# A change to a kernel

A Trainium2 kernel in Tile for eight cores. Each change is traced through the code before it is run; then its result is given, and at the end why.

## The inputs

From the reference program:

~~~python
kernel_name = 'mk_sandwich_d1_jaxref_r4_0dc602'
_drawn_inputs = setup_float32
def setup_float32(seed: int=0):
    np.random.seed(seed)
    _w = jnp.asarray
    def _L0_attn_setup():
        import jax, jax.numpy as jnp
        import numpy as np
        D_MODEL = 256
        NUM_HEADS = 16
        D_K = D_MODEL // NUM_HEADS
        B, S = (4, 512)
        key = jax.random.key(0)
        k1, k2, k3 = jax.random.split(key, 3)
        x = jax.random.normal(k1, (B, S, D_MODEL), dtype=jnp.float32)
        w_qkv = jax.random.normal(k2, (3, NUM_HEADS, D_K, D_MODEL), dtype=jnp.float32) / np.sqrt(D_MODEL)
        w_o = jax.random.normal(k3, (D_MODEL, D_MODEL), dtype=jnp.float32) / np.sqrt(D_MODEL)
        return {'x': x, 'w_qkv': w_qkv, 'w_o': w_o}
    _L0_attn_in = _L0_attn_setup()
    def _L0_ffn_setup():
        import jax, jax.numpy as jnp
        import numpy as np
        D_MODEL, D_FF, RANK = (256, 1024, 64)
        B, S = (4, 1024)
        key = jax.random.key(0)
        ks = jax.random.split(key, 7)
        return {'x': jax.random.normal(ks[0], (B, S, D_MODEL), dtype=jnp.float32), 'U1': jax.random.normal(ks[1], (D_MODEL, RANK), dtype=jnp.float32) * 0.02, 'V1': jax.random.normal(ks[2], (RANK, D_FF), dtype=jnp.float32) * 0.02, 'b1': jnp.zeros((D_FF,), dtype=jnp.float32), 'U2': jax.random.normal(ks[3], (D_FF, RANK), dtype=jnp.float32) * 0.02, 'V2': jax.random.normal(ks[4], (RANK, D_MODEL), dtype=jnp.float32) * 0.02, 'b2': jnp.zeros((D_MODEL,), dtype=jnp.float32)}
    _L0_ffn_in = _L0_ffn_setup()
    _d = {'L0_attn_x': _L0_attn_in['x'], 'L0_attn_w_qkv': _L0_attn_in['w_qkv'], 'L0_attn_w_o': _L0_attn_in['w_o'], 'L0_ffn_U1': _L0_ffn_in['U1'], 'L0_ffn_V1': _L0_ffn_in['V1'], 'L0_ffn_b1': _L0_ffn_in['b1'], 'L0_ffn_U2': _L0_ffn_in['U2'], 'L0_ffn_V2': _L0_ffn_in['V2'], 'L0_ffn_b2': _L0_ffn_in['b2']}
    _x0 = _d['L0_attn_x']
    _d['L0_attn_x'] = jax.random.normal(jax.random.fold_in(jax.random.key(0), 1), (8, 1024, 256), dtype=_x0.dtype)
    del _x0
    return _d
def setup_float32(seed=0):
    import zlib
    import numpy as np
    out = dict(_drawn_inputs(seed))
    spreads = {'L0_ffn_b1': (0.0, 0.1), 'L0_ffn_b2': (0.0, 0.1)}
    factors = {'L0_ffn_U1': 3.59, 'L0_ffn_V1': 3.605}
    for name, (base, spread) in spreads.items():
        noise = np.random.default_rng([zlib.crc32(name.encode()), seed]).standard_normal(out[name].shape)
        drawn = base * np.exp(spread * noise) if base else spread * noise
        out[name] = jnp.asarray(drawn.astype(out[name].dtype))
    for name, factor in factors.items():
        out[name] = (out[name] * factor).astype(out[name].dtype)
    return out
def setup_inputs():
    return {k: jnp.asarray(v).astype(jnp.bfloat16) for k, v in setup_float32(0).items()}
~~~

## The kernel

This version passes the check below.

~~~python
from concourse import mybir
import concourse.bass as bass
from concourse.masks import make_identity
FP = mybir.dt.float32
BF = mybir.dt.bfloat16
AF = mybir.ActivationFunctionType
ALU = mybir.AluOpType
EPS = 1e-5
NCH = 4
CW = 256
def input_shard_spec():
    return {"L0_attn_x": (("core_a", "core_b", "hbm"), None, None)}
def kernel(tc, ins, outs):
    nc = tc.nc
    out = outs[0]
    x_d = ins["L0_attn_x"][0].rearrange("(c t p) m -> c p t m", c=NCH, p=128)
    wqkv_d = ins["L0_attn_w_qkv"].rearrange("q h k m -> (q h k) m").rearrange("(r p) m -> p r m", p=128)
    with tc.sbuf_pool(name="const", bufs=1) as cp, \
         tc.sbuf_pool(name="work", bufs=2) as wp, \
         tc.sbuf_pool(name="ptp", bufs=8) as ptp, \
         tc.psum_pool(name="scp", bufs=3) as scp, \
         tc.psum_pool(name="avp", bufs=1) as avp, \
         tc.psum_pool(name="msp", bufs=1) as msp:
        xs = [cp.tile([128, 2, 256], BF, name=f"x{c}") for c in range(NCH)]
        wq_sb = cp.tile([128, 6, 256], BF, name="wq_sb")
        wo_sb = cp.tile([128, 2, 256], BF, name="wo_sb")
        u1 = cp.tile([128, 2, 64], BF, name="u1")
        v1 = cp.tile([65, 1024], BF, name="v1")
        u2 = cp.tile([128, 8, 64], BF, name="u2")
        v2 = cp.tile([65, 256], BF, name="v2")
        nc.sync.dma_start(out=xs[0][:], in_=x_d[0])
        nc.scalar.dma_start(out=wq_sb[:], in_=wqkv_d)
        for c in range(1, NCH):
            nc.sync.dma_start(out=xs[c][:], in_=x_d[c])
        nc.sync.dma_start(out=wo_sb[:], in_=ins["L0_attn_w_o"].rearrange("(r p) d -> p r d", p=128))
        nc.sync.dma_start(out=u1[:], in_=ins["L0_ffn_U1"].rearrange("(c p) r -> p c r", p=128))
        nc.sync.dma_start(out=v1[0:64, :], in_=ins["L0_ffn_V1"][:, :])
        nc.sync.dma_start(out=v1[64:65, :], in_=ins["L0_ffn_b1"][:].unsqueeze(0))
        nc.sync.dma_start(out=u2[:], in_=ins["L0_ffn_U2"].rearrange("(c p) r -> p c r", p=128))
        nc.sync.dma_start(out=v2[0:64, :], in_=ins["L0_ffn_V2"][:, :])
        nc.sync.dma_start(out=v2[64:65, :], in_=ins["L0_ffn_b2"][:].unsqueeze(0))
        warm = cp.tile([128, 512], BF, name="warm")
        nc.vector.memset(warm[:], 0.0)
        ident = cp.tile([128, 128], BF, name="ident")
        make_identity(nc, ident[:])
        nhalf = cp.tile([128, 2], FP, name="nhalf")
        nc.gpsimd.memset(nhalf[:], -0.5)
        wqk = cp.tile([128, 2, 4, 2, 4, 32], BF, name="wqk")
        nc.gpsimd.memset(wqk[:], 0.0)
        wv = cp.tile([128, 2, 256], BF, name="wv")
        woT = cp.tile([128, 2, 256], BF, name="woT")
        va = cp.tile([128, 8, 16, 17], BF, name="va")
        nc.gpsimd.memset(va[:], 1.0)
        xT = [cp.tile([128, 2, CW], BF, name=f"xT{c}") for c in range(NCH)]
        qT = [cp.tile([128, 4, CW], BF, name=f"qT{c}") for c in range(NCH)]
        kT = [cp.tile([128, 4, CW], BF, name=f"kT{c}") for c in range(NCH)]
        x1 = [cp.tile([128, 2, 256], FP, name=f"x1_{c}") for c in range(NCH)]
        nmr = [cp.tile([128, 2], FP, name=f"nmr{c}") for c in range(NCH)]
        res = [cp.tile([128, 2, 256], BF, name=f"res{c}") for c in range(NCH)]
        pT1 = [cp.tile([65, CW], BF, name=f"pT1_{c}") for c in range(NCH)]
        qf = [cp.tile([65, CW], BF, name=f"qf_{c}") for c in range(NCH)]
        for c in range(NCH):
            nc.gpsimd.memset(pT1[c][64:65, :], 1.0)
            nc.gpsimd.memset(qf[c][64:65, :], 1.0)
        every = [cp.tile([128, 8, 512], BF, name=f"ev{c}") for c in range(NCH)]
        def stats(src, tag):
            st = wp.tile([128, 2, 6], FP, name="st" + tag)
            mv = wp.tile([128, 2, 2], FP, name="mv" + tag)
            ve = wp.tile([128, 2], FP, name="ve" + tag)
            rs = wp.tile([128, 2], FP, name="rs" + tag)
            for t in range(2):
                nc.vector.bn_stats(st[:, t, :], src[t])
                nc.vector.bn_aggr(mv[:, t, :], st[:, t, :])
            nc.vector.tensor_scalar(ve[:], mv[:, :, 1], EPS, None, op0=ALU.add)
            nc.gpsimd.tensor_tensor(rs[:], ve[:], nhalf[:], op=ALU.pow)
            return mv, rs
        def ln_T(src, dst, tag):
            mv, rs = stats(src, tag)
            xn = wp.tile([128, 2, 256], BF, name="xn" + tag)
            for t in range(2):
                nc.vector.tensor_scalar(xn[:, t, :], src[t], mv[:, t, 0:1], rs[:, t:t + 1],
                                        op0=ALU.subtract, op1=ALU.mult)
            yield
            ps = msp.tile([128, 2, 256], BF, name="ms")
            for mc in range(2):
                for t in range(2):
                    nc.tensor.transpose(ps[:, mc, t * 128:(t + 1) * 128], xn[:, t, mc * 128:(mc + 1) * 128], ident[:])
            nc.vector.tensor_copy(dst[:], ps[:])
            yield
        def wtrans(r):
            ps = scp.tile([128, 2, 1024], BF, name="sc")[:, 0, 0:256].rearrange("p (c d) -> p c d", c=2)
            for mc in range(2):
                nc.tensor.transpose(ps[:, mc, :], wq_sb[:, r, mc * 128:(mc + 1) * 128], ident[:])
            if r < 4:
                qk, half = r // 2, r % 2
                dst = wqk[:, qk, half * 2:half * 2 + 2, :, :, 0:16].rearrange("p i c s d -> p (c s) i d")
                src = ps.rearrange("p c (s i d) -> p (c s) i d", i=2, d=16)
            else:
                dst = wv[:, :, (r - 4) * 128:(r - 3) * 128]
                src = ps
            if r % 2 == 0:
                nc.scalar.copy(dst, src)
            else:
                nc.vector.tensor_copy(dst, src)
        def prep(c):
            yield from ln_T([xs[c][:, t, :] for t in range(2)], xT[c], "a")
            n = 0
            for qk, dst in ((0, qT[c]), (1, kT[c])):
                big = scp.tile([128, 4, CW], FP, name="sc") if c == 0 else None
                for hp in range(2):
                    ps = big[:, hp * 2:hp * 2 + 2, :] if c == 0 else msp.tile([128, 2, CW], FP, name="ms")[:]
                    for t in range(2):
                        T = hp * 2 + t
                        for mc in range(2):
                            nc.tensor.matmul(ps[:, t, :], lhsT=wqk[:, qk, T, mc, :, :].rearrange("p s d -> p (s d)"),
                                             rhs=xT[c][:, mc, :], start=(mc == 0), stop=(mc == 1))
                    if c == 0 and hp == 0:
                        nc.scalar.copy(dst[:, hp * 2:hp * 2 + 2, :], ps)
                    else:
                        nc.vector.tensor_copy(dst[:, hp * 2:hp * 2 + 2, :], ps)
                    yield
            ps = msp.tile([128, 2, 256], FP, name="ms")
            for t in range(2):
                for mc in range(2):
                    nc.tensor.matmul(ps[:, t, :], lhsT=xT[c][:, mc, t * 128:(t + 1) * 128], rhs=wv[:, mc, :],
                                     start=(mc == 0), stop=(mc == 1))
            nc.vector.tensor_copy(va[:, 2 * c:2 * c + 2, :, 0:16], ps[:].rearrange("p t (h d) -> p t h d", d=16))
            yield
        def wo_prep():
            for r in range(2):
                ps = msp.tile([128, 2, 128], BF, name="ms")
                for dc in range(2):
                    nc.tensor.transpose(ps[:, dc, :], wo_sb[:, r, dc * 128:(dc + 1) * 128], ident[:])
                nc.vector.tensor_copy(woT[:, :, r * 128:(r + 1) * 128], ps[:])
                yield
        units = []
        for c in range(NCH):
            for g in range(4):
                for kb in range(2 * c + 2):
                    units.append((c, g, kb))
        st_sc, st_pt, st_av = {}, {}, {}
        def S(n):
            c, g, kb = units[n]
            gp, gl = g // 2, g % 2
            w0 = 128 if kb == 2 * c + 1 else 0
            sc = scp.tile([128, 2, 2, CW], FP, name="sc")
            st_sc[n] = sc
            for i in range(2):
                for b in range(2):
                    j, T = 2 * gl + b, 2 * gp + i
                    nc.tensor.matmul(sc[:, b, i, w0:], lhsT=kT[kb // 2][32 * j:32 * j + 32, T, (kb % 2) * 128:(kb % 2) * 128 + 128],
                                     rhs=qT[c][32 * j:32 * j + 32, T, w0:], start=True, stop=True)
        def E(n):
            c, g, kb = units[n]
            w0 = 128 if kb == 2 * c + 1 else 0
            sc = st_sc.pop(n)
            pt = ptp.tile([128, 4, CW], BF, name="pt")
            st_pt[n] = pt
            nc.scalar.activation(pt[:, :, w0:], sc[:].rearrange("p b i q -> p (b i) q")[:, :, w0:], AF.Exp, scale=0.25)
            if kb >= 2 * c:
                nc.gpsimd.affine_select(out=pt[:, :, w0:w0 + 128], in_=pt[:, :, w0:w0 + 128], pattern=[[0, 4], [1, 128]],
                                        base=0, channel_multiplier=-1, compare_op=ALU.is_ge, fill=0.0)
        def A(n):
            c, g, kb = units[n]
            gp, gl = g // 2, g % 2
            pt = st_pt.pop(n)
            if (c, gp) not in st_av:
                st_av[c, gp] = avp.tile([128, 2, 8, 17], FP, name="av")
            av = st_av[c, gp]
            last = kb == 2 * c + 1
            for t in range(1 if last else 0, 2):
                for j in range(4):
                    nc.tensor.matmul(av[:, t, gl * 4 + j, :], lhsT=pt[:, j, t * 128:(t + 1) * 128], rhs=va[:, kb, g * 4 + j, :],
                                     start=(gl == 0 and kb == 0 and t == 0 and j == 0), stop=last,
                                     skip_group_check=True)
            if gl == 1 and last:
                if gp == 0:
                    st_at[c] = wp.tile([128, 2, 256], BF, name="at")
                rc = wp.tile([128, 2, 8], FP, name="rc")
                nc.vector.reciprocal(rc[:], av[:, :, :, 16])
                nc.vector.tensor_tensor(st_at[c][:, :, gp * 128:(gp + 1) * 128].rearrange("p t (h d) -> p t h d", d=16), av[:, :, :, 0:16],
                                        rc[:].unsqueeze(3).to_broadcast([128, 2, 8, 16]), op=ALU.mult)
                if gp == 1:
                    bg.append(post(c))
        st_at = {}
        def post(c):
            at = st_at[c]
            yield
            yield
            aT = wp.tile([128, 2, CW], BF, name="aT")
            ps = msp.tile([128, 2, CW], BF, name="ms")
            for dc in range(2):
                for t in range(2):
                    nc.tensor.transpose(ps[:, dc, t * 128:(t + 1) * 128], at[:, t, dc * 128:(dc + 1) * 128], ident[:])
            nc.vector.tensor_copy(aT[:], ps[:])
            yield
            po = msp.tile([128, 2, 256], FP, name="ms")
            for t in range(2):
                for dc in range(2):
                    nc.tensor.matmul(po[:, t, :], lhsT=aT[:, dc, t * 128:(t + 1) * 128], rhs=woT[:, dc, :],
                                     start=(dc == 0), stop=(dc == 1))
            mv, rs = stats([po[:, t, :] for t in range(2)], "b")
            for t in range(2):
                nc.vector.scalar_tensor_tensor(x1[c][:, t, :], po[:, t, :], rs[:, t:t + 1], xs[c][:, t, :], op0=ALU.mult, op1=ALU.add)
            nc.vector.scalar_tensor_tensor(nmr[c][:], mv[:, :, 0], -1.0, rs[:], op0=ALU.mult, op1=ALU.mult)
            yield
            yield
            yield
            yield
            hT = wp.tile([128, 2, CW], BF, name="hT")
            for _ in ln_T([x1[c][:, t, :] for t in range(2)], hT, "c"):
                yield
                yield
            pp = msp.tile([64, CW], FP, name="ms")
            for mc in range(2):
                nc.tensor.matmul(pp[:], lhsT=u1[:, mc, :], rhs=hT[:, mc, :], start=(mc == 0), stop=(mc == 1))
            nc.vector.tensor_copy(pT1[c][0:64, :], pp[:])
            yield
        gst = {}
        def ffn_h(c, hf):
            if hf == 0:
                gst[c] = wp.tile([128, 8, CW], BF, name="gs")
            ph = scp.tile([128, 4, CW], FP, name="sc")
            for f in range(4):
                ff = hf * 4 + f
                nc.tensor.matmul(ph[:, f, :], lhsT=v1[:, ff * 128:(ff + 1) * 128], rhs=pT1[c][:], start=True, stop=True)
            nc.scalar.activation(gst[c][:, hf * 4:hf * 4 + 4, :], ph[:], AF.Gelu_apprx_tanh)
        def ffn_o(c):
            gs = gst[c]
            pq = msp.tile([64, CW], FP, name="ms")
            for f in range(8):
                nc.tensor.matmul(pq[:], lhsT=u2[:, f, :], rhs=gs[:, f, :], start=(f == 0), stop=(f == 7))
            nc.vector.tensor_copy(qf[c][0:64, :], pq[:])
            yield
            pf = msp.tile([128, 2, 256], FP, name="ms")
            for t in range(2):
                nc.tensor.matmul(pf[:, t, :], lhsT=qf[c][:, t * 128:(t + 1) * 128], rhs=v2[:], start=True, stop=True)
            mv, rs = stats([pf[:, t, :] for t in range(2)], "d")
            cst = wp.tile([128, 2], FP, name="cst")
            nc.vector.tensor_tensor(cst[:], mv[:, :, 0], rs[:], op=ALU.mult)
            nc.vector.tensor_tensor(cst[:], nmr[c][:], cst[:], op=ALU.subtract)
            ft = wp.tile([128, 2, 256], FP, name="ft")
            for t in range(2):
                nc.vector.scalar_tensor_tensor(ft[:, t, :], pf[:, t, :], rs[:, t:t + 1], x1[c][:, t, :], op0=ALU.mult, op1=ALU.add)
                nc.vector.tensor_scalar(res[c][:, t, :], ft[:, t, :], cst[:, t:t + 1], None, op0=ALU.add)
            yield
        bg = []
        def step():
            if bg:
                gen = bg.pop(0)
                try:
                    next(gen)
                    bg.append(gen)
                except StopIteration:
                    step()
        prep_gen = {c: prep(c) for c in range(1, NCH)}
        def finish(gen):
            for _ in gen:
                pass
        with tc.manual_schedule(engines={mybir.EngineType.PE, mybir.EngineType.Activation}):
            wps = msp.tile([128, 512], FP, name="ms")
            for _ in range(8):
                nc.tensor.matmul(wps[:], lhsT=warm[:, 0:128], rhs=warm[:], start=True, stop=True)
            for r in range(6):
                wtrans(r)
            finish(prep(0))
            bg.append(prep_gen[1])
            step()
            bg.append(wo_prep())
            N = len(units)
            S(0)
            S(1)
            started = 1
            for n in range(0, N, 2):
                for m in (n + 2, n + 3):
                    if m < N:
                        if units[m][0] != units[m - 1][0]:
                            finish(prep_gen[units[m][0]])
                        S(m)
                E(n)
                E(n + 1)
                if n >= 1:
                    A(n - 1)
                A(n)
                c = units[n][0]
                if c + 1 > started and c + 1 < NCH:
                    started = c + 1
                    bg.insert(0, prep_gen[c + 1])
                step()
                step()
            A(N - 1)
            tasks = [(cc_, hf) for cc_ in range(NCH - 1) for hf in range(2)]
            for k in range(len(tasks)):
                step()
                step()
                ffn_h(*tasks[k])
                if tasks[k][1] == 1:
                    bg.append(ffn_o(tasks[k][0]))
            while bg:
                step()
            for hf in range(2):
                ffn_h(NCH - 1, hf)
            finish(ffn_o(NCH - 1))
        with tc.collective(replica_groups=[list(range(8))], shared_outs=[e[:] for e in every], sems=4) as cc:
            for c in range(NCH):
                cc.remote_dma_broadcast_einops(every[c][:], res[c][:].rearrange("p t m -> p (t m)"), remote_sem=cc.sems[c], repeat="R p f -> S p R f")
            for c in range(NCH):
                cc.wait_inc(cc.sems[c], 16, acquire=[every[c][:]])
        od = out.rearrange("r (c t p) m -> c p r t m", c=NCH, p=128)
        for c in range(NCH):
            ev = every[c][:].rearrange("p r (t m) -> p r t m", t=2)
            for t in range(2):
                eng = nc.sync if t == 0 else nc.scalar
                eng.dma_start(out=od[c][:, :, t, :], in_=ev[:, :, t, :])
~~~

## The check

Each version is built for the chip and then run in the instruction-level simulator with its race detector on. The run must end, and the outputs must be finite and agree with the reference within bounds. A version can fail by a data race, a semaphore race, a deadlock, NaN or inf, wrong values, a read of memory that it has not written, or a refusal by the build. The simulator fills memory that was never written with NaN and refuses most reads of bytes that still belong to an earlier tile. Tile gives a tile its slot at its first write; tiles of one tag take their slots in the order in which the code first writes them, while other ready work may be reordered; a deadlock over slots is found when the kernel is built.

## Change 1, to the kernel above

~~~diff
--- before.py
+++ after.py
@@ -76,6 +76,7 @@
             return mv, rs
         def ln_T(src, dst, tag):
             mv, rs = stats(src, tag)
+            yield
             xn = wp.tile([128, 2, 256], BF, name="xn" + tag)
             for t in range(2):
                 nc.vector.tensor_scalar(xn[:, t, :], src[t], mv[:, t, 0:1], rs[:, t:t + 1],
@@ -200,17 +201,13 @@
                     nc.tensor.matmul(po[:, t, :], lhsT=aT[:, dc, t * 128:(t + 1) * 128], rhs=woT[:, dc, :],
                                      start=(dc == 0), stop=(dc == 1))
             mv, rs = stats([po[:, t, :] for t in range(2)], "b")
+            yield
             for t in range(2):
                 nc.vector.scalar_tensor_tensor(x1[c][:, t, :], po[:, t, :], rs[:, t:t + 1], xs[c][:, t, :], op0=ALU.mult, op1=ALU.add)
             nc.vector.scalar_tensor_tensor(nmr[c][:], mv[:, :, 0], -1.0, rs[:], op0=ALU.mult, op1=ALU.mult)
             yield
-            yield
-            yield
-            yield
             hT = wp.tile([128, 2, CW], BF, name="hT")
-            for _ in ln_T([x1[c][:, t, :] for t in range(2)], hT, "c"):
-                yield
-                yield
+            yield from ln_T([x1[c][:, t, :] for t in range(2)], hT, "c")
             pp = msp.tile([64, CW], FP, name="ms")
             for mc in range(2):
                 nc.tensor.matmul(pp[:], lhsT=u1[:, mc, :], rhs=hT[:, mc, :], start=(mc == 0), stop=(mc == 1))
@@ -236,6 +233,7 @@
             for t in range(2):
                 nc.tensor.matmul(pf[:, t, :], lhsT=qf[c][:, t * 128:(t + 1) * 128], rhs=v2[:], start=True, stop=True)
             mv, rs = stats([pf[:, t, :] for t in range(2)], "d")
+            yield
             cst = wp.tile([128, 2], FP, name="cst")
             nc.vector.tensor_tensor(cst[:], mv[:, :, 0], rs[:], op=ALU.mult)
             nc.vector.tensor_tensor(cst[:], nmr[c][:], cst[:], op=ALU.subtract)
@@ -257,7 +255,7 @@
         def finish(gen):
             for _ in gen:
                 pass
-        with tc.manual_schedule(engines={mybir.EngineType.PE, mybir.EngineType.Activation}):
+        with tc.manual_schedule(engines={mybir.EngineType.PE, mybir.EngineType.Activation, mybir.EngineType.DVE}):
             wps = msp.tile([128, 512], FP, name="ms")
             for _ in range(8):
                 nc.tensor.matmul(wps[:], lhsT=warm[:, 0:128], rhs=warm[:], start=True, stop=True)
@@ -265,6 +263,7 @@
                 wtrans(r)
             finish(prep(0))
             bg.append(prep_gen[1])
+            step()
             step()
             bg.append(wo_prep())
             N = len(units)
@@ -279,15 +278,16 @@
                         S(m)
                 E(n)
                 E(n + 1)
-                if n >= 1:
+                if n >= 2:
+                    A(n - 2)
                     A(n - 1)
-                A(n)
                 c = units[n][0]
                 if c + 1 > started and c + 1 < NCH:
                     started = c + 1
                     bg.insert(0, prep_gen[c + 1])
                 step()
                 step()
+            A(N - 2)
             A(N - 1)
             tasks = [(cc_, hf) for cc_ in range(NCH - 1) for hf in range(2)]
             for k in range(len(tasks)):
~~~

### Trace

1. The hunks, in order.
 - `ln_T`: a `yield` after `stats`; `mv`, `rs` (work pool, bufs=2) live across it.
 - `post`: a `yield` after `stats(..., "b")`, before the reads of `po` (PSUM tag "ms"); three bare yields go, and `ln_T` is driven by `yield from`.
 - `ffn_o`: a `yield` after `stats(..., "d")`, before the reads of `pf` (tag "ms").
 - `manual_schedule`: DVE joins PE and Activation.
 - One more `step()` before the loop.
 - `A` lags by a pair: `A(n - 2)`, `A(n - 1)` in the loop, `A(N - 2)`, `A(N - 1)` after it.

2. PSUM by banks: "sc" is 4 KiB, two banks, times 3 = 6; "av" is 2·8·17·4 = 1088 B, one bank; "ms" is 2 KiB, one bank. That makes 8 of 8, unchanged. "ms" has exactly one slot (`bufs=1`), so each new "ms" tile waits for the last access of the one before.

3. `ln_T` yield: which PSUM is held across it? For tags "a" and "c", `src` is `xs` or `x1`, both SBUF constants, and `ps = msp.tile(...)` comes after the next yield and is copied out before the following one. No "ms" tile is held here. The "mva"/"rsa" rings see one prep at a time in flight, and their readers come one step later. This closes at `bufs=2`.

4. Lag of `A`: at trip n, `E(n)` and `E(n+1)` fill "pt" while n-2 and n-1 are still unread: 4 live of 8. For "sc", `S(n+3)` needs the slot of n, freed by `E(n)`; that exp depends only on `S(n)`, already earlier on PE, so it proceeds. First trip: no A. n=2: A(0), A(1). Last trip n=78: A(76), A(77), then A(78), A(79) after the loop. Every unit is consumed once, in order.

5. `post` yield: can another generator write "ms" while `po` is held? The units are 8 for c=0 (0–7), 16 for c=1 (8–23), 24 and 32, N=80. Running `bg`:
 - Before the loop: prep1 takes two yields; `bg`=[prep1, wo].
 - n=0: prep1 transposes, wo r=0. n=2: prep1 q hp0, wo r=1. n=4: prep1 q hp1, wo ends, prep1 k hp0.
 - n=6: `finish(prep_gen[1])` before S(8); the steps then empty `bg`.
 - n=8: A(6), A(7); unit 7 is g=3 and last, so `bg.append(post(0))`; then `bg.insert(0, prep_gen[2])`. `bg`=[prep2, post0]. Steps: prep2 stats, post0 first yield.
 - n=10: prep2 xn, post0 second yield.
 - n=12: prep2 transposes and copy, post0 `aT`.
 - n=14: prep2 q hp0; post0 writes `po`, runs `stats`, and stops at the new yield with `po` unread by `scalar_tensor_tensor`.
 - n=16: prep2 q hp1 comes first: `msp.tile([128, 2, CW], FP, name="ms")`, matmuls, then `nc.vector.tensor_copy(dst[...], ps)`. Only afterwards does post0 emit `scalar_tensor_tensor(x1[c]..., po[:, t, :], ...)`.

6. Does some order escape? The hp1 matmul on PE needs the single "ms" slot, so it waits for the release of `po`, after the two `scalar_tensor_tensor` instructions. Those are on DVE, which the change puts under the manual schedule, in code order; the hp1 `tensor_copy` stands before them and waits for the hp1 matmul. The Trainium skill's account of independent engines synchronised by semaphores, with VectorE a strict FIFO, leaves no way past a blocked copy. The cycle is matmul → `po` release → `scalar_tensor_tensor` → `tensor_copy` → matmul. It depends on no timing.

7. Would it have closed without DVE in the list? DVE could then have placed the `po` reads ahead of the copy, since their inputs (`rs`, `xs[0]`, `po`) do not need prep2. The DVE ordering and the held tile make the cycle together.

8. `ffn_o` yield: `pf` is held likewise. In the tail ffn_o generators share `bg` with other posts and ffn_o's, whose steps allocate "ms" and copy on DVE, so the same shape is likely there. The final `finish(ffn_o(NCH - 1))` runs alone and would be safe.

9. Remaining: operands and shapes are unaltered, and the broadcast with its `wait_inc` of 16 is untouched. "mvb"/"rsb" still precede their readers under the same names.

10. Weighing: the values, rings "pt" and "sc", and the lagged `A` hold. The cycle at n=16 over the one "ms" slot is certain on every schedule allowed and is met while slots are being assigned. The forecast is a deadlock found at build.

Verdict before the run: it deadlocks (chance of passing: 3 in 100).

### Result

The version deadlocked.

~~~text
concourse.bass_interp.DeadlockException: Deadlock detected!
Tile ms_645 (needed by I-646, InstMatmult from kernel.py::116) is waiting for a slot of tag 'ms' (without tag= or offset=, a tile's tag is its name) of pool 'msp' (bufs=1); all of that tag's slots are held by ms_600.
If the tiles on a line above must be live at the same time, raise bufs= for their tag or give some of them another tag.
Core 0, ins I-647, InstMatmult from kernel.py::116 deadlocked waiting for instruction I-646, InstMatmult from kernel.py::116 to start in instruction I-647
Core 0, ins I-648, InstMatmult from kernel.py::116 deadlocked waiting for instruction I-647, InstMatmult from kernel.py::116 to start in instruction I-648
Core 0, ins I-650, InstTensorCopy from kernel.py::121 deadlocked waiting for instruction I-647, InstMatmult from kernel.py::116 to complete in instruction I-650
Core 0, ins I-650, InstTensorCopy from kernel.py::121 deadlocked waiting for instruction I-649, InstMatmult from kernel.py::116 to complete in instruction I-650
Core 0, ins I-651, InstTensorScalarPtr from kernel.py::206 deadlocked waiting for instruction I-650, InstTensorCopy from kernel.py::121 to start in instruction I-651
Core 0, ins I-652, InstTensorScalarPtr from kernel.py::206 deadlocked waiting for instruction I-651, InstTensorScalarPtr from kernel.py::206 to start in instruction I-652
Core 0, ins I-653, InstTensorScalarPtr from kernel.py::207 deadlocked waiting for instruction I-652, InstTensorScalarPtr from kernel.py::206 to start in instruction I-653
Core 0, ins I-655, InstMatmult from kernel.py::152 deadlocked waiting for instruction I-649, InstMat
~~~

## Trying a fix

Steps 5 and 6 found this: ms_600 is likely `po`, ms_645 the tile that I-646 (line 116) writes; I-650 (line 121) blocks the reads I-651 and I-652 (line 206). Both held tiles, `po` and step 8's `pf`, need an SBUF copy before their yields, which then stay.

~~~diff
--- before.py
+++ after.py
@@ -202,7 +202,9 @@
                                      start=(dc == 0), stop=(dc == 1))
             mv, rs = stats([po[:, t, :] for t in range(2)], "b")
-            yield
-            for t in range(2):
-                nc.vector.scalar_tensor_tensor(x1[c][:, t, :], po[:, t, :], rs[:, t:t + 1], xs[c][:, t, :], op0=ALU.mult, op1=ALU.add)
+            pos = wp.tile([128, 2, 256], FP, name="pos")
+            nc.vector.tensor_copy(pos[:], po[:])
+            yield
+            for t in range(2):
+                nc.vector.scalar_tensor_tensor(x1[c][:, t, :], pos[:, t, :], rs[:, t:t + 1], xs[c][:, t, :], op0=ALU.mult, op1=ALU.add)
             nc.vector.scalar_tensor_tensor(nmr[c][:], mv[:, :, 0], -1.0, rs[:], op0=ALU.mult, op1=ALU.mult)
             yield
@@ -234,4 +236,6 @@
                 nc.tensor.matmul(pf[:, t, :], lhsT=qf[c][:, t * 128:(t + 1) * 128], rhs=v2[:], start=True, stop=True)
             mv, rs = stats([pf[:, t, :] for t in range(2)], "d")
+            pfs = wp.tile([128, 2, 256], FP, name="pfs")
+            nc.vector.tensor_copy(pfs[:], pf[:])
             yield
             cst = wp.tile([128, 2], FP, name="cst")
@@ -240,5 +244,5 @@
             ft = wp.tile([128, 2, 256], FP, name="ft")
             for t in range(2):
-                nc.vector.scalar_tensor_tensor(ft[:, t, :], pf[:, t, :], rs[:, t:t + 1], x1[c][:, t, :], op0=ALU.mult, op1=ALU.add)
+                nc.vector.scalar_tensor_tensor(ft[:, t, :], pfs[:, t, :], rs[:, t:t + 1], x1[c][:, t, :], op0=ALU.mult, op1=ALU.add)
                 nc.vector.tensor_scalar(res[c][:, t, :], ft[:, t, :], cst[:, t:t + 1], None, op0=ALU.add)
             yield
~~~

Every "ms" tile now has its last access before a yield, so each slot wait points backward in code order. The fp32 copies keep the values. The two new tags add 8 KiB per partition to roughly 135 KiB, below 208. Their rings of two suffice: posts do not overlap, and the ffn_o generators reach their held stage in turn. An unseen fault of the DVE order remains the main risk, a small one. Chance of passing: 92 in 100.

The patched version passed the check.

The run confirms that the patched version passes; it was not run on a chip. The patch cures the fault: both "ms" tiles are read out before their yields, and all that the change set out to do stays. It gives up 8 KiB of SBUF per partition and adds a VectorE copy per call. No run tested the `pfs` hunk alone. By the code, no other "ms" tile is held across a yield.

## Why change 1 failed

The rule is in code and message: a one-slot PSUM tile must have its last read in the code before the consumer of a later tile of its tag, if that consumer shares an ordered queue with the read. The first kernel had no yield between `stats` and those reads, and left DVE unlisted.

The build stops while the instructions are being ordered, so no program exists and nothing reaches a chip.

The trace in hindsight. Steps 5 and 6 decided it, and both hold. The result settles that DVE keeps code order under `manual_schedule`. Step 7, on a version without DVE in the list, was not run; it rests on the check's statement that other ready work may be reordered. Step 8's second fault was not reached by the run; by the code it is real: in the tail, `pf` of `ffn_o(1)` is held while `post(3)` writes `pp` and copies it on DVE first. The patched version copies `pf` to `pfs` before the yield, so it does not have it.

To carry over. When a yield is inserted into an interleaved generator, or another engine is put under manual order, check for each yield which PSUM tile is still unread across it, and whether another generator can allocate the same one-slot tag and queue its copy ahead of that read on a manually ordered engine.
